# A change to a kernel

A Trainium2 kernel in raw Bass. Each change is traced through the code before it is run; then its result is given, and at the end why.

## The inputs

The reference program's inputs, by name, type and shape:

~~~text
x: float32 [6250, 512]
src: int32 [100000]
dst: int32 [100000]
node_vec1: float32 [6250, 1]
L0_gnn_W1: float32 [512, 8]
L0_gnn_b1: float32 [8]
L0_gnn_gamma: float32 [8]
L0_gnn_beta: float32 [8]
L0_gnn_W2: float32 [8, 512]
L0_gnn_b2: float32 [512]
L0_ffn_w_gate: float32 [1408, 512]
L0_ffn_w_up: float32 [1408, 512]
L0_ffn_w_down: float32 [512, 1408]
L1_gnn_alpha: float32 []
L1_gnn_W: float32 [512, 512]
L1_gnn_b: float32 [512]
L1_ffn_switch_w: float32 [16, 512]
L1_ffn_switch_b: float32 [16]
L1_ffn_expert_w: float32 [16, 512, 512]
L1_ffn_expert_b: float32 [16, 512]
~~~

## The kernel

This version passes the check below. Parts that the changes do not touch are left out, as marked.

~~~python
import concourse.bass as bass
from concourse import mybir
from contextlib import ExitStack
F32 = mybir.dt.float32
F32R = mybir.dt.float32r
BF16 = mybir.dt.bfloat16
F16 = mybir.dt.float16
I32 = mybir.dt.int32
I16 = mybir.dt.int16
U32 = mybir.dt.uint32
ALU = mybir.AluOpType
ACT = mybir.ActivationFunctionType
AX = mybir.AxisListType.X
ds = bass.ds
P = 128
N = 6250
D = 512
DK = D // P
NT = -(-N // P)
# ... lines 20 to 22 left out
EB = 7
EP = 112
C = EB * EP
U = 20
COLS = 4
V = 8
VS = 4
CU = -(-C // U)
CV = C // V
CX = C + U - 1
BY_U = -(-(1 << 16) // U)
assert all(n * BY_U >> 16 == n // U for n in range(C + 2 * U))
Q = 4
CQ = C // Q
FAR = NT * P
H = 8
H3 = 3 * H
HX = 32
F = 1408
FB = F // P
# ... lines 43 to 50 left out
class Steps:
    def __init__(self, eng, sem):
        self.eng, self.sem, self.n, self.i, self.per = eng, sem, 0, None, 0
    def body(self, i, per, first=0):
        self.i, self.per, self.start, self.k = i - first, per, self.n, 0
    def end(self, times):
        assert self.k == self.per, (self.k, self.per)
        self.n, self.i = self.start + times * self.per, None
    def step(self, ins):
        ins.then_inc(self.sem, 1)
        if self.i is None:
            self.n += 1
            self.eng.wait_ge(self.sem, self.n)
        else:
            self.k += 1
            self.eng.wait_ge(self.sem, self.i * self.per + (self.start + self.k))
def bc(ap, shape):
    return ap.to_broadcast(list(shape))
# ... lines 69 to 98 stand in the diff
def chunk_at(nc, first, b, k, size):
    at = nc.s_assert_within(first + b * U + k, 0, CX - size, skip_runtime_bounds_check_because=
                            "first + units * U <= CX, as block A computes the ranges")
    return ds(at, size)
def build_unit(nc, dve, t, ranges, dstT, tiota, onehot, msg, rest, mstage, split, ready, used, msg_ready):
    c0, units, rows, before = tile_range(dve, ranges, t, (0, 1, 2, 3))
    with dve.Fori(0, units) as b:
        dve.wait_ge(msg_ready, rows + b * (U // VS))
        dve.wait_ge(used, before + b + 1)
        at = chunk_at(nc, c0, b, 0, U)
        hi, mid, lo = (mstage[:, :, j * H:(j + 1) * H] for j in range(3))
        nc.vector.tensor_copy(hi, msg[:, at, :]).then_inc(split, 1)
        dve.wait_ge(split, (before + b) * 3 + 1)
        nc.vector.tensor_tensor(rest[:], msg[:, at, :], hi, ALU.subtract).then_inc(split, 1)
        dve.wait_ge(split, (before + b) * 3 + 2)
        nc.vector.tensor_copy(mid, rest[:]).then_inc(split, 1)
        dve.wait_ge(split, (before + b) * 3 + 3)
        nc.vector.tensor_tensor(lo, rest[:], mid, ALU.subtract)
        nc.vector.tensor_tensor(onehot[:], bc(tiota[:].unsqueeze(1), (P, U, P)),
                                bc(dstT[:, at].unsqueeze(2), (P, U, P)), ALU.is_equal).then_inc(ready, 1)
        dve.wait_ge(ready, before + b + 1)
def sum_rows(nc, pe, t, ranges, mstage, identb, zerob, acc, onehot, ready, used):
    units, before = tile_range(pe, ranges, t, (1, 3))
    nc.tensor.matmul(acc, identb[:], zerob[:, 0:H3], start=True, stop=False)
    with pe.Fori(0, units) as b:
        pe.wait_ge(ready, before + b + 1)
        for k in range(U):
            last = nc.tensor.matmul(acc, onehot[:, k, :], mstage[:, k, :], start=False, stop=False)
        last.then_inc(used, 1)
    return nc.tensor.matmul(acc, identb[:], zerob[:, 0:H3], start=False, stop=True)
def sum_columns(nc, pe, t, ranges, own, mstage, identb, zerob, acc, onehot, ready, used):
    units, before = tile_range(pe, ranges, t, (1, 3))
    for j in range(COLS):
        nc.tensor.matmul(acc[j * HX:(j + 1) * HX, :], own if j == 0 else zerob[:], identb[:], start=True, stop=False)
    with pe.Fori(0, units) as b:
        pe.wait_ge(ready, before + b + 1)
        for k in range(U):
            j = k % COLS
            last = nc.tensor.matmul(acc[j * HX:j * HX + H3, :], mstage[:, k, :], onehot[:, k, :], start=False, stop=False)
        last.then_inc(used, 1)
    for j in range(COLS):
        last = nc.tensor.matmul(acc[j * HX:(j + 1) * HX, :], zerob[:], identb[:], start=False, stop=True)
    return last
GROUPS = ((0, 1, 2, 3), (4, 5, 6))
def groups(loop, part):
# ... lines 144 to 166 left out
    def group(i, g, after, before):
        def beside(*place):
            if before is not None:
                run(behind.get(place, ()), *before)
            if after is not None:
                run(ahead.get(place, ()), *after)
# ... lines 173 to 181 left out
    for place in sorted(ahead):
        run(ahead[place], 0, 0)
# ... lines 184 to 192 left out
    for place in sorted(behind):
        run(behind[place], G - 1, 1)
# ... lines 195 to 205 left out
def program(nc, x, src, dst, node_vec, W1, b1, gamma, beta, W2, b2, w_gate, w_up, w_down,
            alpha, Wg, bg, switch_w, switch_b, expert_w, expert_b, out):
    with ExitStack() as whole:
        def sb(ctx, name, shape, dt):
            return ctx.enter_context(nc.sbuf_tensor(name, shape, dt))
        def pb(ctx, name, shape, dt):
            return ctx.enter_context(nc.psum_tensor(name, shape, dt))
        stage_sems = []
        def sem(name):
            stage_sems.append(nc.alloc_semaphore(name=name))
            return stage_sems[-1]
# ... lines 217 to 222 left out
        whole.enter_context(nc.allow_non_contiguous_dma(reason="small vectors and tables"))
        extremes = dram("extremes", (2, C), F32)
        units_row = dram("units_row", (1, 3, CQ), I32)
        lasts = dram("lasts", (1, NT), F32)
        expert_rows = dram("expert_rows", (SLOTS + P, D), F32)
        y_rows = dram("y_rows", (SLOTS, D), F32)
        z_rows = dram("z_rows", (NT * P, D), F32)
        hid1_rows = dram("hid1_rows", (NT * P, H), F32)
        hid2_rows = dram("hid2_rows", (NT * P, H), F32)
        x2_rows = dram("x2_rows", (NT * P, D), F32)
        xn2_rows = dram("xn2_rows", (NT * P, 2 * D), F16)
        wd_rows = dram("wd_rows", (FB, P, 2, D), F32)
# ... lines 235 to 249 stand in the diff
            "span var std degs degs_std fence span_ps spanr row_ps ranges pool hid1 stored ".split())}
        x_in = [sem(f"a_x_in{k}") for k in range(G)]
        with ExitStack() as ctx:
            src_em = sb(ctx, "src_em", [EP, EB * P], I32)
            dst_em = sb(ctx, "dst_em", [EP, EB * P], I32)
            src_f = sb(ctx, "src_f", [EP, EB * P], F32)
            dst_f = sb(ctx, "dst_f", [EP, EB * P], F32)
            hi_i = sb(ctx, "hi_i", [EP, EB * P], I32)
            hi_f = sb(ctx, "hi_f", [EP, EB, P], F32)
            lohi_i = sb(ctx, "lohi_i", [P, 3, C], I32)
            lo_f = sb(ctx, "lo_f", [P, C], F32)
            hiT_f = sb(ctx, "hiT_f", [P, C], F32)
# ... lines 262 to 267 left out
            rowi = sb(ctx, "rowi", [1, 3, NT], I32)
            w1 = sb(ctx, "w1", [P, DK, H], F32)
# ... lines 270 to 273 left out
            var = sb(ctx, "var", [P, G], F32)
# ... lines 275 to 280 left out
            h1 = sb(ctx, "h1", [P, NT, H], F32)
            HU = 14
            HG = C // (G * HU)
# ... lines 284 to 289 left out
            block = ctx.enter_context(nc.Block())
            @block.sync
            def _(sp):
# ... lines 293 to 302 left out
                with sp.Fori(1, G - 1) as i:
# ... lines 304 to 315 left out
                sp.dma_start(hid1_rows.rearrange("(t p) f -> p t f", p=P), hid[:]).then_inc(s["stored"], 16)
                sp.wait_ge(s["stored"], 16)
            @block.gpsimd
            def _(pool):
# ... lines 320 to 332 left out
                nc.gpsimd.memset(dstT[:, C:CX], FAR).then_inc(s["const"], 1)
            @block.vector
            def _(dve):
# ... lines 336 to 403 left out
                with dve.Fori(0, G) as i:
# ... lines 405 to 410 left out
                    dve.sem_inc(s["fence"], 1)
# ... lines 412 to 415 left out
                    nc.vector.tensor_copy(sig[:, 0:1], var[:, 0:1]).then_inc(s["var"], 1)
                    for m in range(2):
                        histogram(i, m)
                    dve.wait_ge(s["std"], i + 1)
# ... lines 420 to 437 left out
            def _(act):
# ... lines 439 to 443 left out
                with act.Fori(0, G) as i:
                    act.wait_ge(s["var"], i + 1)
                    nc.scalar.activation(rs[:, :, 0], var[:], ACT.Sqrt).then_inc(s["std"], 1)
# ... lines 447 to 457 left out
                    nc.scalar.copy(h1[:, ds(i * G, G), :].rearrange("p a b -> p (a b)"), pH[:, 0:G * H]).then_inc(s["h_used"], 1)
# ... lines 459 to 461 left out
            def _(pe):
# ... lines 463 to 484 left out
                def layer1(i, k):
# ... lines 486 to 488 left out
                    for c in range(DK):
                        last = nc.tensor.matmul(pH[:, k * H:(k + 1) * H], xT[:, k % 2, c * P:(c + 1) * P], w1[:, c, :],
# ... lines 491 to 498 left out
                with pe.Fori(0, G) as i:
# ... lines 500 to 505 left out
                        layer1(i, k)
                        if k % 2 == 0:
                            histogram(i, 2 + k // 2)
                    for m in range(2 + -(-G // 2), HG):
                        histogram(i, m)
                nc.tensor.matmul(pD[:, 0:NT], identb[:], zeros[:], start=False, stop=True).then_inc(s["hist"], 1)
        ffn = whole.enter_context(ExitStack())
        wgu = [sb(ffn, f"wgu_{n}", [P, 2 * FB, DK, P], F32R) for n in ("hi", "lo")]
        msg = sb(ffn, "msg", [P, CX, H], F32)
        onehot = sb(ffn, "onehot", [P, U, P], BF16)
# ... lines 516 to 530 stand in the diff
            wdraw = sb(ctx, "wdraw", [P, FB, P], F32)
            wdq = sb(ctx, "wdq", [P, 2, FB, P], F32)
            wdT = sb(ctx, "wdT", [P, 2, FB, P], F32R)
            sc = sb(ctx, "sc", [P, 3, FB], F32)
            vec = sb(ctx, "vec", [P, 3, H], F32)
            agg = sb(ctx, "agg", [P, NT, H], F32)
            sq = sb(ctx, "sq", [P, NT, H], F32)
            mean = sb(ctx, "mean", [P, NT], F32)
            var = sb(ctx, "bvar", [P, NT], F32)
            rstd = sb(ctx, "rstd", [P, NT], F32)
            nw = sb(ctx, "bnw", [P, NT], F32)
            rest = sb(ctx, "rest", [P, 2, NT * H], F32)
            sig = sb(ctx, "bsig", [P, 1], F32)
            zeros = sb(ctx, "zeros", [P, D], F32)
            units = sb(ctx, "units", [1, 3, CQ], I32)
            ext = sb(ctx, "ext", [1, 2, C], F32)
            ur = sb(ctx, "ur", [1, 5, CQ], F32)
            tr = sb(ctx, "tr", [1, 6, NT], F32)
            ti = sb(ctx, "ti", [1, 2, NT], I32)
# ... lines 550 to 552 left out
            block = ctx.enter_context(nc.Block())
            @block.sync
            def _(sp):
                sp.wait_ge(s["zero"], 1)
                with sp.Fori(0, (SLOTS + P) // P) as i:
                    sp.dma_start(expert_rows[ds(i * P, P), :], zeros[:]).then_inc(s["zeroed"], 16)
                rest_rows = (SLOTS + P) % P
                sp.dma_start(expert_rows[SLOTS + P - rest_rows:SLOTS + P, :], zeros[0:rest_rows, :]).then_inc(s["zeroed"], 16)
                sp.dma_start(ext[0:1, :, :], extremes.rearrange("(a m) c -> a m c", a=1)).then_inc(s["ext_in"], 16)
                sp.dma_start(tr[0:1, 0, :], lasts).then_inc(s["ext_in"], 16)
                for j, v in enumerate((b1, gamma, beta)):
                    sp.dma_start(vec[:, j, :], v.partition_broadcast(P)).then_inc(s["small_in"], 16)
                with sp.Fori(0, FB) as i:
                    for j, w in enumerate((w_gate, w_up)):
                        wait_alone(sp, s["wq"], i * 2 + (j + 1), s["fence_sp"])
                        sp.dma_start(wraw[:, j, :, :].rearrange("p a b -> p (a b)"), w[ds(i * P, P), :]).then_inc(w_in[j], 16)
                with sp.Fori(0, DK) as i:
                    wait_alone(sp, s["d_wq"], i + 1, s["fence_sp"])
                    sp.dma_start(wdraw[:].rearrange("p a b -> p (a b)"), w_down[ds(i * P, P), :]).then_inc(wd_in, 16)
                    wait_alone(sp, s["d_lo"], (i + 1) * 3 + 1, s["fence_sp"])
                    for j in range(2):
                        sp.dma_start(wd_rows[:, :, j, ds(i * P, P)].rearrange("b f o -> f b o"),
                                     wdT[:, j, :, :].bitcast(F32)).then_inc(s["d_out"], 16)
                    wait_alone(sp, s["d_out"], (i + 1) * 32, s["fence_sp"])
                sp.wait_ge(s["tables"], 1)
                sp.dma_start(units_row, units[:]).then_inc(s["tables_out"], 16)
                sp.wait_ge(s["tables_out"], 16)
                sp.wait_ge(s["zeroed"], ((SLOTS + P) // P + 1) * 16)
                sp.wait_ge(s["hid2"], 1)
                sp.dma_start(hid2_rows.rearrange("(t p) f -> p t f", p=P), hid[:]).then_inc(s["stored"], 16)
                sp.wait_ge(s["stored"], 16)
# ... lines 584 to 590 stand in the diff
                own = Steps(dve, s["dve"])
                own.step(nc.vector.memset(zeros[:], 0.0))
                dve.sem_inc(s["zero"], 1)
                dve.sem_inc(s["wq"], 2)
                dve.sem_inc(s["d_wq"], 1)
                def quantize(w, q, n):
                    full = (P, n, P)
                    scale, over, under = (sc[:, j, 0:n] for j in range(3))
                    own.step(nc.vector.tensor_reduce(scale, w, AX, ALU.add, apply_absolute_value=True))
                    own.step(nc.vector.tensor_scalar(scale, scale, 1.0 / P, EPS, ALU.mult, ALU.add))
# ... lines 601 to 606 left out
                with dve.Fori(0, FB) as i:
                    own.body(i, 14)
                    for j in range(2):
                        dve.wait_ge(w_in[j], (i + 1) * 16)
                        quantize(wraw[:, j], [wq[:, j, 0], wq[:, j, 1]], DK).then_inc(s["wq"], 1)
                        dve.wait_ge(s["wq"], i * 2 + (j + 3))
                    for j in range(2):
                        dve.wait_ge(s["hi"], i * 2 + (j + 1))
                        at = wgu[1][:, ds(i + j * FB, 1)].rearrange("p a b c -> p (a b) c")
                        hi = wgu[0][:, ds(i + j * FB, 1)].rearrange("p a b c -> p (a b) c").bitcast(F32)
                        nc.vector.tensor_tensor(at, pW[j][:], hi, ALU.subtract).then_inc(s["lo_done"], 1)
                own.end(FB)
                with dve.Fori(0, DK) as i:
                    own.body(i, 7)
                    dve.wait_ge(wd_in, (i + 1) * 16)
                    quantize(wdraw[:], [wdq[:, 0], wdq[:, 1]], FB).then_inc(s["d_wq"], 1)
                    dve.wait_ge(s["d_wq"], i + 2)
                    for m in range(3):
                        g = slice(4 * m, min(4 * m + 4, FB))
                        dve.wait_ge(s["d_hi"], i * 3 + (m + 1))
                        nc.vector.tensor_tensor(wdT[:, 1, g, :], pW[m % 2][:, 0:g.stop - g.start, :],
                                                wdT[:, 0, g, :].bitcast(F32), ALU.subtract).then_inc(s["d_lo"], 1)
                own.end(DK)
                dve.wait_ge(s["ext_in"], 32)
# ... lines 631 to 642 left out
                dve.sem_inc(s["tables"], 1)
                own.step(nc.vector.tensor_copy(tiota[:], iota[:]))
                with dve.Fori(0, NT) as t:
                    own.body(t, 1)
                    build_unit(nc, dve, t, ranges, dstT, tiota, onehot, msg, mrest, mstage, s["split"], s["onehot"], s["used"], s["msg"])
                    dve.wait_ge(s["agg"], t + 1)
                    own.step(nc.vector.tensor_scalar_add(tiota[:], tiota[:], float(P)))
                    nc.vector.tensor_reduce(agg[:, ds(t, 1), :].rearrange("p a b -> p (a b)"),
                                            acc.rearrange("p (a f) -> p f a", f=H), AX, ALU.add).then_inc(s["agg_used"], 1)
                own.end(NT)
                dve.wait_ge(s["agg_used"], NT + 1)
                dve.wait_ge(s["small_in"], 48)
                full = (P, NT, H)
# ... lines 656 to 659 left out
                tt(agg[:], agg[:], hid[:], ALU.add)
                tt(agg[:], agg[:], per_node(dinv), ALU.mult)
                tt(agg[:], agg[:], b1_, ALU.add)
                own.step(nc.vector.tensor_reduce(mean[:], agg[:], AX, ALU.add))
                own.step(nc.vector.tensor_scalar_mul(mean[:], mean[:], 1.0 / H))
                tt(agg[:], agg[:], per_node(mean), ALU.subtract)
                tt(sq[:], agg[:], agg[:], ALU.mult)
                own.step(nc.vector.tensor_reduce(var[:], sq[:], AX, ALU.add))
                own.step(nc.vector.tensor_scalar(var[:], var[:], 1.0 / H, EPS, ALU.mult, ALU.add))
                nc.vector.memset(sig[:], 0.0).then_inc(s["var"], 1)
                dve.wait_ge(s["std"], 1)
                newton(nc, own, rstd[:], var[:], nw[:])
                tt(agg[:], agg[:], per_node(rstd), ALU.mult)
                tt(agg[:], agg[:], gamma_, ALU.mult)
                tt(agg[:], agg[:], beta_, ALU.add)
                own.step(nc.vector.tensor_scalar_max(agg[:], agg[:], 0.0))
                tt(hid[:], agg[:], per_node(dinv), ALU.mult)
                dve.sem_inc(s["hid2"], 1)
                own.step(nc.vector.memset(own3[:], 0.0))
                split3(nc, own, own3, hid, rest)
                for j in range(3):
                    own.step(nc.vector.tensor_copy(own3[:, :, H3 + j], degroot[:]))
                    if j < 2:
                        own.step(nc.vector.tensor_tensor(degroot[:], degroot[:], own3[:, :, H3 + j], ALU.subtract))
            @block.scalar
            def _(act):
                with act.Fori(0, FB) as i:
                    for j in range(2):
                        act.wait_ge(s["ps"], i * 2 + (j + 1))
                        nc.scalar.copy(wgu[0][:, ds(i + j * FB, 1)].rearrange("p a b c -> p (a b) c"), pW[j][:]).then_inc(s["hi"], 1)
                with act.Fori(0, DK) as i:
                    act.wait_ge(s["d_wq"], i + 2)
                    for m in range(3):
                        g = slice(4 * m, min(4 * m + 4, FB))
                        act.wait_ge(s["d_ps"], i * 3 + (m + 1))
                        nc.scalar.copy(wdT[:, 0, g, :], pW[m % 2][:, 0:g.stop - g.start, :]).then_inc(s["d_hi"], 1)
                act.wait_ge(s["var"], 1)
                nc.scalar.activation(rstd[:], var[:], ACT.Sqrt).then_inc(s["std"], 1)
            @block.tensor
            def _(pe):
                pe.sem_inc(s["used"], 1)
                pe.sem_inc(s["agg_used"], 1)
                pe.sem_inc(s["lo_done"], 2)
                with pe.Fori(0, FB) as i:
                    for j in range(2):
                        pe.wait_ge(s["wq"], i * 2 + (j + 3))
                        pe.wait_ge(s["lo_done"], i * 2 + (j + 1))
                        for k in range(DK):
                            last = nc.tensor.transpose(pW[j][:, k, :], wq[:, j, 0, k, :], ident[:])
                        last.then_inc(s["ps"], 1)
                pe.wait_ge(s["lo_done"], 2 * FB + 2)
                pe.sem_inc(s["d_lo"], 1)
                with pe.Fori(0, DK) as i:
                    pe.wait_ge(s["d_wq"], i + 2)
                    for m in range(3):
                        pe.wait_ge(s["d_lo"], i * 3 + (1 if m < 2 else 2))
                        for k in range(4 * m, min(4 * m + 4, FB)):
                            last = nc.tensor.transpose(pW[m % 2][:, k - 4 * m, :], wdq[:, 0, k, :], ident[:])
                        last.then_inc(s["d_ps"], 1)
                with pe.Fori(0, NT) as t:
                    pe.wait_ge(s["agg_used"], t + 1)
                    sum_rows(nc, pe, t, ranges, mstage, identb, zerob, acc, onehot,
# ... lines 722 to 731 stand in the diff
        wd_in = [sem(f"c_wd_in{j}") for j in range(2)]
        with ExitStack() as ctx:
            xr = sb(ctx, "xr", [P, G, D], F32)
            xn = sb(ctx, "xn", [P, 2, D], F32)
            xT = [sb(ctx, f"xT{g}", [P, 2, DK, len(ks) * P], F32R) for g, ks in enumerate(GROUPS)]
            hT = sb(ctx, "hT", [P, 2, 2, 4 * P], F32R)
            sil = sb(ctx, "sil", [P, 4 * P], F32)
            wd = sb(ctx, "wd", [P, 2, 2, D], F32R)
            w2b = sb(ctx, "w2b", [P, D], F32)
            own_rows = sb(ctx, "own_rows", [P, 4, HX], BF16)
# ... lines 742 to 754 left out
            aggT = sb(ctx, "aggT", [P, 4, P], F32)
            st = part("statistics", 4, 6)
            mv = part("mean and variance", 2, 4, 2)
            var = part("variance", 2, 4)
# ... lines 759 to 762 left out
            pA = pb(ctx, "pAc", [P, 512], F32)
            pB = pb(ctx, "pB", [P, DK, P], F32)
            pB_flat = pB[:].rearrange("p a b -> p (a b)")
            acc = pA[:, 0:P]
            block = ctx.enter_context(nc.Block())
            SMALL_IN = (3 * COLS + 3 + 2) * 16
            def before_tile(eng, name, i, k, n):
                if not isinstance(i, int) or i * G + k >= n:
                    eng.wait_ge(s[name], i * G + (k - n + 1))
            def steps_before(i, g, f):
# ... lines 773 to 779 stand in the diff
                def load_x(i, k):
                    last = isinstance(i, int) and i * G + k == NT - 1
                    rows = LAST if last else P
                    sp.dma_start(xr[0:rows, k, :], x[ds((i * G + k) * P, rows), :]).then_inc(x_in[k], 16)
                full = (NT - 1) * P
                sp.wait_ge(s["nv_clear"], 1)
                for j in range(COLS):
                    for m in range(3):
                        at = j * HX + m * H
                        sp.dma_start(w2b[at:at + H, :], W2).then_inc(s["small_in"], 16)
                for m in range(3):
                    sp.dma_start(w2b[H3 + m:H3 + m + 1, :], b2.rearrange("(a n) -> a n", a=1)).then_inc(s["small_in"], 16)
                sp.dma_start(nv[:, 0:NT - 1], node_vec[0:full, :].rearrange("(t p) a -> p (t a)", p=P)).then_inc(s["small_in"], 16)
                sp.dma_start(nv[0:LAST, NT - 1:NT], node_vec[full:N, :]).then_inc(s["small_in"], 16)
                for k in range(G):
                    load_x(0, k)
                def gate(i, g, f):
                    step, slot = steps_before(i, g, f), (g * FB + f) % 2
                    wait_alone(sp, s["down"], step + 1, s["fence_sp"])
                    sp.dma_start(wd[:, slot, :, :].bitcast(F32), wd_rows[f]).then_inc(wd_in[slot], 16)
                def rows(i, k, j):
                    T = i * G + k
                    wait_alone(sp, s["x2"], T + 2, s["fence_sp"])
                    sp.dma_start(x2_rows[ds(T * P, P), :], xr[:, k, :]).then_inc(x2_out[k], 16)
                    wait_alone(sp, s["row_lo"], T + 2, s["fence_sp"])
                    sp.dma_start(xn2_rows[ds(T * P, P), :], pair[:].rearrange("p a b -> p (a b)")).then_inc(row_out, 16)
                    wait_alone(sp, row_out, T * 16 + 16, s["fence_sp"])
                    sp.sem_inc(s["row_stored"], 1)
                    if not isinstance(i, int) or i < G - 1:
                        wait_alone(sp, x2_out[k], (i + 1) * 16, s["fence_sp"])
                        load_x(i + 1, k)
                groups(sp.Fori, Part(gate=gate, rows=rows))
# ... lines 812 to 814 left out
            def _(pe):
                for n in ("used", "silu", "hmul", "xT_lo"):
                    pe.sem_inc(s[n], 1)
                pe.sem_inc(s["down"], 2)
                pe.wait_ge(s["small_in"], SMALL_IN)
                def sums(i, k, j):
                    T = i * G + k
                    wait_alone(pe, s["own_rows"], T + 1, s["fence_pe"])
                    if not (isinstance(i, int) and i == 0 and k == 0):
                        wait_alone(pe, s["aggT"], T, s["fence_pe"])
                    sum_columns(nc, pe, T, ranges, own_rows[:, j, :], mstage, identb, zerob, acc, onehot,
                                s["onehot"], s["used"]).then_inc(s["agg"], 1)
                def layer1(i, k, j):
                    T = i * G + k
                    wait_alone(pe, s["relu"] if j else s["xT_lo"], T if j else T + 1, s["fence_pe"])
                    wait_alone(pe, s["aggT"], T + 1, s["fence_pe"])
                    nc.tensor.matmul(pB_flat, aggT[:, j, :], w2b[:], start=True, stop=True).then_inc(s["conv"], 1)
                def turn(i, k, j):
                    T = i * G + k
                    wait_alone(pe, s["xn"], T + 1, s["fence_pe"])
                    wait_alone(pe, s["xT_lo"], T + 1, s["fence_pe"])
# ... lines 836 to 838 left out
                def hidden(ps, i, g, f, which):
                    hi, lo = (w[:, which * FB + f] for w in wgu)
                    x_hi, x_lo = xT[g][:, 0], xT[g][:, 1]
                    n = len(GROUPS[g]) * P
                    terms = [(w, v, c) for c in range(DK) for w, v in ((hi, x_hi), (hi, x_lo), (lo, x_hi))]
# ... lines 844 to 846 left out
                def gate(i, g, f):
                    if f == 0:
                        wait_alone(pe, s["xT_lo"], i * G + (GROUPS[g][-1] + 2), s["fence_pe"])
                    wait_alone(pe, s["silu"], steps_before(i, g, f) + 1, s["fence_pe"])
                    hidden(pG, i, g, f, 0).then_inc(s["gate_ps"], 1)
                def up(i, g, f):
                    wait_alone(pe, s["hmul"], steps_before(i, g, f) + 1, s["fence_pe"])
                    hidden(pU, i, g, f, 1).then_inc(s["up_ps"], 1)
                def down(i, g, f):
                    step = steps_before(i, g, f)
                    slot = (g * FB + f) % 2
                    if f == 0:
                        wait_alone(pe, s["x2"], i * G + GROUPS[g][0] + 1, s["fence_pe"])
                    wait_alone(pe, wd_in[slot], (i * FB + ((g * FB + f) // 2 + 1)) * 16, s["fence_pe"])
                    wait_alone(pe, s["h_lo"], step + 2, s["fence_pe"])
# ... lines 862 to 869 left out
            def _(act):
# ... lines 871 to 874 left out
                def sums(i, k, j):
                    T = i * G + k
                    act.wait_ge(s["agg"], T + 1)
                    before_tile(act, "conv", i, k, 3)
                    nc.scalar.copy(aggT[:, j, :], acc).then_inc(s["aggT"], 1)
                def layer1(i, k, j):
                    T = i * G + k
                    act.wait_ge(s["conv"], T + 1)
# ... lines 883 to 886 left out
                    nc.scalar.activation(xn[:, j % 2, :], pB_flat, ACT.Relu, scale=dinv[:, ds(T, 1)]).then_inc(s["relu"], 1)
                def scale(i, g):
                    n = len(GROUPS[g])
                    act.wait_ge(s["var"], i * 2 + (g + 1))
                    nc.scalar.activation(rs[:, 0, 0:n, 0], var[:, 0, 0:n], ACT.Sqrt).then_inc(s["std"], 1)
# ... lines 892 to 912 left out
                def scale_rows(i, g):
                    n = len(GROUPS[g])
                    act.wait_ge(s["var2"], i * 2 + (g + 1))
                    nc.scalar.activation(rs[:, 1, 0:n, 0], var[:, 1, 0:n], ACT.Sqrt).then_inc(s["std2"], 1)
# ... lines 917 to 928 left out
            def _(dve):
# ... lines 930 to 932 left out
                nc.vector.memset(nv[:], 0.0).then_inc(s["nv_clear"], 1)
                def build(i, k, j):
                    T = i * G + k
                    before_tile(dve, "agg", i, k, 3)
                    nc.vector.tensor_copy(own_rows[:, j, :], own3[:, ds(T, 1), :].rearrange("p a b -> p (a b)")).then_inc(s["own_rows"], 1)
                    build_unit(nc, dve, T, ranges, dstT, tiota, onehot, msg, mrest, mstage, s["split"], s["onehot"], s["used"], s["msg"])
                    own.step(nc.vector.tensor_scalar_add(tiota[:], tiota[:], float(P)))
                def layer1(i, k, j):
                    T = i * G + k
                    if isinstance(i, int) and i == 0:
                        dve.wait_ge(s["small_in"], SMALL_IN)
                    dve.wait_ge(s["relu"], T + 1)
# ... lines 945 to 947 left out
                def stats_of(g, m, ready):
# ... lines 949 to 952 left out
                    dve.sem_inc(s["fence_dve"], 1)
# ... lines 954 to 956 left out
                    own.step(nc.vector.tensor_scalar_add(var[:, m, 0:len(ks)], mv[:, m, 0:len(ks), 1], EPS))
                    dve.sem_inc(ready, 1)
                def scales_of(g, m, done):
                    n = len(GROUPS[g])
                    newton(nc, own, rs[:, m, 0:n, 0], var[:, m, 0:n], spare4[:, 0:n])
# ... lines 962 to 964 left out
                def stats(i, g):
                    dve.wait_ge(s["x1"], i * G + (GROUPS[g][-1] + 1))
                    dve.wait_ge(s["xT_lo"], i * G + (GROUPS[g][0] + 1))
                    stats_of(g, 0, s["var"])
                def scale(i, g):
                    dve.wait_ge(s["std"], i * 2 + (g + 1))
# ... lines 971 to 990 left out
                    stats_of(g, 1, s["var2"])
                def scale_rows(i, g):
                    dve.wait_ge(s["std2"], i * 2 + (g + 1))
                    scales_of(g, 1, s["rs2"])
                def rows(i, k, j):
                    T = i * G + k
                    dve.wait_ge(s["row_hi"], T + 1)
                    nc.vector.tensor_tensor(pair[:, 1, :], xn[:, j % 2, :], pair[:, 0, :], ALU.subtract).then_inc(s["row_lo"], 1)
                groups(dve.Fori, Part(build=build, layer1=layer1, stats=stats, scale=scale, turn=turn, up=up,
                                      residual=residual, scale_rows=scale_rows, rows=rows,
# ... lines 1001 to 1006 stand in the diff
            "const wT_ps wT scaled aT_ps aT conv x3 var std rs xf xT_ps xT logits lg_done lg expd onehot cum placed "
            "z normed scatter scattered stores stored dve pool".split())}
        landed = [[sem(f"d_landed{h}_{k}") for k in range(Q)] for h in range(4)]
        route = whole.enter_context(ExitStack())
        gidx = sb(route, "gidx", [P, NT], I32)
        pkeep = sb(route, "pkeep", [P, NT], F32)
        with ExitStack() as ctx:
            agg = sb(ctx, "agg3", [P, NT + 1, D], F32)
            rows = sb(ctx, "rows", [P, 4, Q, 2 * D], F16)
            units = sb(ctx, "units3", [1, 3, CQ], I32)
            idx = sb(ctx, "idx3", [P, 4, Q], I32)
# ... lines 1018 to 1020 left out
            dstF = sb(ctx, "dstF", [P, C], F32)
# ... lines 1022 to 1041 left out
            var = sb(ctx, "dvar", [P, G], F32)
# ... lines 1043 to 1054 left out
            sidx = sb(ctx, "sidx", [P, G], I32)
# ... lines 1056 to 1063 left out
            block = ctx.enter_context(nc.Block())
# ... lines 1065 to 1072 left out
            def third(loop, tile, early, late, enter, leave):
# ... lines 1074 to 1076 left out
                def body(i):
                    fixed = isinstance(i, int)
                    for k in range(G):
                        place = 0
# ... lines 1081 to 1102 left out
            def plan(**step):
                def table(places):
# ... lines 1105 to 1129 left out
            def _(pool):
# ... lines 1131 to 1138 left out
                def issue(u, h):
                    wait_alone(pool, s["rows_used"], u + 1, s["fence"])
                    nc.gpsimd.tensor_copy(idx[:, h, :], srcT[:, ds(u * Q, Q)]).then_inc(s["idx"], 1)
                    wait_alone(pool, s["idx"], u + 1, s["fence"])
                    for k in range(Q):
                        nc.gpsimd.indirect_dma_start(
                            rows[:, h, k, :], None, xn2_rows,
                            bass.IndirectOffsetOnAxis(ap=idx[:, h, k:k + 1], axis=0)).then_inc(landed[h][k], 16)
                def drain(h, times):
                    for k in range(Q):
                        pool.wait_ge(landed[h][k], times * 16)
# ... lines 1150 to 1160 left out
                def finish(i, k):
                    T = i * G + k
                    wait_alone(pool, s["normed"], T + 1, s["fence"])
# ... lines 1164 to 1168 left out
            def _(sp):
                sp.dma_start(units[:], units_row).then_inc(s["tables_in"], 16)
                sp.dma_start(wg[:], Wg.rearrange("(m p) d -> p m d", p=P)).then_inc(s["w_in"], 16)
                sp.dma_start(bgb[:], bg.partition_broadcast(P)).then_inc(s["small_in"], 16)
                sp.dma_start(alp[:], alpha.partition_broadcast(P)).then_inc(s["small_in"], 16)
                sp.dma_start(sw[:], switch_w).then_inc(s["small_in"], 16)
                sp.dma_start(swb[:], switch_b.partition_broadcast(P)).then_inc(s["small_in"], 16)
                def load(i, k):
                    T = i * G + k
                    wait_alone(sp, s["x3"], T + 1, s["fence_sp"])
# ... lines 1179 to 1181 left out
                def finish(i, k):
                    T = i * G + k
                    wait_alone(sp, s["z"], T + 1, s["fence_sp"])
                    sp.dma_start(z_rows[ds(T * P, P), :], zb[:, k % 2, :]).then_inc(s["stores"], 16)
                    wait_alone(sp, s["stores"], T * 16 + 16, s["stored"])
                third(sp.Fori, ((1, load), (0, None), (0, None)), *plan(finish=finish), lambda i: None, lambda: None)
            @block.tensor
            def _(pe):
# ... lines 1190 to 1196 left out
                pe.wait_ge(s["small_in"], 64)
# ... lines 1198 to 1213 left out
                with pe.Fori(0, CQ // 4) as i:
                    for h in range(4):
# ... lines 1216 to 1218 left out
                        wait_alone(pe, s["rows_ready"], u + 1, s["fence_pe"])
                        with pe.Fori(0, tiles) as k:
                            wait_alone(pe, s["oh_ready"], visits + k + 1, s["fence_pe"])
                            wait_alone(pe, s["added"], value(pe, free), s["fence_pe"])
                            visit(h)
                            pe.reg_mov(free, visits + k + 3)
                def turn_sums(i, k):
                    T = i * G + k
                    wait_alone(pe, s["scaled"], T + 1, s["fence_pe"])
                    wait_alone(pe, s["aT"], T + before(k), s["fence_pe"])
# ... lines 1229 to 1231 left out
                def convolve(i, k):
                    T = i * G + k
                    wait_alone(pe, s["aT"], T + (1 + FREE), s["fence_pe"])
                    wait_alone(pe, s["x3"], T + before(k), s["fence_pe"])
                    for c in range(DK):
                        last = nc.tensor.matmul(pW[k % 2][:], aT[:, k % 2, c, :], wgT[:, c, :], start=(c == 0), stop=(c == DK - 1))
                    last.then_inc(s["conv"], 1)
                def turn(i, k):
                    T = i * G + k
                    wait_alone(pe, s["xf"], T + 1, s["fence_pe"])
                    wait_alone(pe, s["xT"], T + before(k), s["fence_pe"])
# ... lines 1243 to 1245 left out
                def logits(i, k):
                    T = i * G + k
                    wait_alone(pe, s["xT"], T + (1 + FREE), s["fence_pe"])
                    if k == 0:
                        wait_alone(pe, s["lg"], i + 1, s["fence_pe"])
# ... lines 1251 to 1254 left out
                def cumulate(i, _):
                    wait_alone(pe, s["onehot"], i + 1, s["fence_pe"])
# ... lines 1257 to 1263 left out
            def _(act):
# ... lines 1265 to 1271 left out
                def sums_out(i, k):
                    T = i * G + k
                    act.wait_ge(s["aT_ps"], T + (1 + FREE))
                    act.wait_ge(s["conv"], T + before(k))
                    nc.scalar.copy(aT[:, k % 2], pT[k % 2][:]).then_inc(s["aT"], 1)
                def stats(i, _):
                    act.wait_ge(s["var"], i + 1)
                    nc.scalar.activation(rs[:, 0, :], var[:], ACT.Sqrt).then_inc(s["std"], 1)
# ... lines 1280 to 1294 left out
                def finish(i, k):
                    T = i * G + k
                    act.wait_ge(s["placed"], i + 1)
                    wait_alone(act, s["stored"], T + before(k), s["fence_act"])
# ... lines 1299 to 1306 left out
            def _(dve):
# ... lines 1308 to 1311 left out
                dve.sem_inc(s["stored"], FREE)
# ... lines 1313 to 1317 left out
                dve.wait_ge(s["small_in"], 64)
# ... lines 1319 to 1328 left out
                def add_pending(v):
                    wait_alone(dve, s["mm_done"], v + 2, s["fence_dve"])
                    wait_alone(dve, s["added"], v + 2, s["fence_dve"])
# ... lines 1332 to 1334 left out
                with dve.Fori(0, CQ // 4) as i:
                    for h in range(4):
# ... lines 1337 to 1339 left out
                        with dve.Fori(0, tiles) as k:
                            tile = within(first + k, NT - 1)
                            wait_alone(dve, s["mm_done"], value(dve, made), s["fence_dve"])
# ... lines 1343 to 1352 left out
                wait_alone(dve, s["added"], visits + tiles + 2, s["fence_dve"])
                def scale(i, k):
                    T = i * G + k
                    wait_alone(dve, s["aT_ps"], T + before(k), s["fence_dve"])
                    nc.vector.tensor_scalar(scaled[:, k % 2, :], agg_at(T), invdeg[:, ds(T, 1)], None,
                                            ALU.mult).then_inc(s["scaled"], 1)
                def residual(i, k):
                    T = i * G + k
                    wait_alone(dve, s["loaded"], T + 1, s["fence_dve"])
# ... lines 1362 to 1365 left out
                    wait_alone(dve, s["conv"], T + (1 + FREE), s["fence_dve"])
# ... lines 1367 to 1369 left out
                def stats(i, _):
                    dve.sem_inc(s["fence_dve"], 1)
# ... lines 1372 to 1375 left out
                    dve.sem_inc(s["var"], 1)
                def scales(i, _):
                    wait_alone(dve, s["std"], i + 1, s["fence_dve"])
# ... lines 1379 to 1383 left out
                def routes(i, _):
                    wait_alone(dve, s["logits"], i * G + (G + FREE), s["fence_dve"])
# ... lines 1386 to 1395 left out
                    dve.sem_inc(s["onehot"], 1)
                def place(i, _):
                    c = [col[:, j, :] for j in range(8)]
                    at = ds(i * G, G)
                    wait_alone(dve, s["cum"], i + 1, s["fence_dve"])
                    wait_alone(dve, s["scattered"], i * G + FREE, s["fence_dve"])
                    for k in range(G):
                        own.step(nc.vector.tensor_tensor(base[:, k + 1, :], pC[:, (G + k) * NX:(G + k + 1) * NX], base[:, k, :], ALU.add))
                    own.step(nc.vector.tensor_tensor(w16[:], pC[:, 0:G * NX].rearrange("p (a b) -> p a b", b=NX), base[:, 0:G, :], ALU.add))
                    nc.vector.tensor_copy(base[:, 0, :], base[:, G, :])
                    own.step(nc.vector.tensor_tensor(w16[:], w16[:], oh16[:], ALU.mult))
                    own.step(nc.vector.tensor_reduce(c[0], w16[:], AX, ALU.add))
                    own.step(nc.vector.tensor_scalar(c[1], c[0], float(CAP), None, ALU.is_le))
                    own.step(nc.vector.scalar_tensor_tensor(c[2], rt[:], float(CAP), c[0], ALU.mult, ALU.add))
                    own.step(nc.vector.tensor_scalar_add(c[2], c[2], -1.0))
                    nc.vector.tensor_tensor(gidx[:, at], c[2], c[1], ALU.mult)
                    own.step(nc.vector.tensor_scalar(c[3], c[2], trash[:], None, ALU.subtract))
                    own.step(nc.vector.tensor_tensor(c[3], c[3], c[1], ALU.mult))
                    nc.vector.tensor_scalar(sidx[:], c[3], trash[:], None, ALU.add)
                    wait_alone(dve, s["expd"], i + 1, s["fence_dve"])
                    own.step(nc.vector.tensor_reduce(c[4], ex[:], AX, ALU.add))
                    own.step(nc.vector.reciprocal(c[4], c[4]))
                    own.step(nc.vector.tensor_mul(c[5], c[4], c[1]))
                    nc.vector.tensor_copy(pkeep[:, at], c[5])
                    own.step(nc.vector.tensor_sub(c[6], c[4], c[5]))
                    own.step(nc.vector.tensor_mul(c[7], c[6], rs[:, 0, :]))
                    nc.vector.tensor_copy(fin[:, 0:2, :], rs[:])
                    nc.vector.tensor_scalar_add(fin[:, 2, :], c[7], 1.0)
                    own.step(nc.vector.tensor_mul(fin[:, 3, :], c[6], rs[:, 1, :]))
                    dve.sem_inc(s["placed"], 1)
# ... lines 1426 to 1429 left out
        s = {n: sem("e_" + n) for n in (
            "y_free y_stored wT_ps wT xT_ps xT y y_ps fence_sp fence_pe fence_dve".split())}
        w_in = [sem(f"e_w_in{j}") for j in range(2)]
        b_in = [sem(f"e_b_in{j}") for j in range(2)]
        r_in = [sem(f"e_r_in{j}") for j in range(ET)]
        y_out = [sem(f"e_y_out{j}") for j in range(ET)]
        with ExitStack() as ctx:
# ... lines 1437 to 1448 left out
            def _(sp):
# ... lines 1450 to 1459 left out
                with sp.Fori(0, NX // 2) as i:
                    for j in range(2):
                        e = i * 2 + j
                        for m, n in enumerate(sizes):
                            wait_alone(sp, s["xT_ps"], e * ET + (ET + m + 1), s["fence_sp"])
                            load_rows((e + 1) % NX, m)
                            wait_alone(sp, s["y"], e * ET + (m + 3), s["fence_sp"])
# ... lines 1467 to 1478 left out
            def _(pe):
# ... lines 1480 to 1483 left out
                with pe.Fori(0, NX // 2) as i:
                    for j in range(2):
                        e = i * 2 + j
                        wait_alone(pe, w_in[j], (i + 1) * 16, s["fence_pe"])
                        for c in range(DK):
                            wait_alone(pe, s["wT"], e * DK + (c + 1), s["fence_pe"])
# ... lines 1490 to 1492 left out
                        def product(m):
                            n = sizes[m]
                            wait_alone(pe, s["xT"], e * ET + (m + 3), s["fence_pe"])
                            if m == 0:
                                wait_alone(pe, s["wT"], e * DK + (DK + 2), s["fence_pe"])
                            wait_alone(pe, s["y"], e * ET + (m + 1), s["fence_pe"])
# ... lines 1499 to 1502 left out
                        for m, n in enumerate(sizes):
                            wait_alone(pe, r_in[m], (e + 1) * 16, s["fence_pe"])
                            wait_alone(pe, s["xT"], e * ET + (m + 1), s["fence_pe"])
# ... lines 1506 to 1512 left out
            def _(act):
# ... lines 1514 to 1527 left out
            def _(dve):
                with dve.Fori(0, NX // 2) as i:
                    for j in range(2):
                        e = i * 2 + j
                        wait_alone(dve, b_in[j], (i + 1) * 16, s["fence_dve"])
                        for m, n in enumerate(sizes):
                            wait_alone(dve, s["y_ps"], e * ET + (m + 1), s["fence_dve"])
                            dve.sem_inc(s["y_free"], 1)
                            wait_alone(dve, s["y_stored"], e * ET + (m + 1), s["fence_dve"])
                            nc.vector.tensor_tensor(ye[0:n, m, :], pY[m % 2][0:n, :], be[0:n, j, :], ALU.add).then_inc(s["y"], 1)
        next_stage()
        s = {n: sem("f_" + n) for n in "idx fence fence_sp fence_dve done out_free".split()}
        y_in, z_in, o_out = ([sem(f"f_{n}{k}") for k in range(G)] for n in ("y_in", "z_in", "o_out"))
        with ExitStack() as ctx:
            idx = sb(ctx, "idx4", [P, G], I32)
# ... lines 1543 to 1547 left out
            def _(pool):
                with pool.Fori(0, G) as i:
                    wait_alone(pool, s["done"], i * G + 1, s["fence"])
                    nc.gpsimd.tensor_copy(idx[:], gidx[:, ds(i * G, G)]).then_inc(s["idx"], 1)
                    wait_alone(pool, s["idx"], i + 1, s["fence"])
                    for k in range(G):
                        nc.gpsimd.indirect_dma_start(yl[:, k, :], None, y_rows,
                                                     bass.IndirectOffsetOnAxis(ap=idx[:, k:k + 1], axis=0)).then_inc(y_in[k], 16)
            @block.sync
            def _(sp):
                def load(i, k):
                    sp.dma_start(zl[:, k, :], z_rows[ds((i * G + k) * P, P), :]).then_inc(z_in[k], 16)
                def store(i, k, rows=P):
                    wait_alone(sp, s["done"], i * G + (k + 2), s["fence_sp"])
# ... lines 1562 to 1575 left out
            def _(dve):
                dve.sem_inc(s["done"], 1)
                dve.sem_inc(s["out_free"], G)
                with dve.Fori(0, G) as i:
                    for k in range(G):
                        T = i * G + k
                        wait_alone(dve, y_in[k], (i + 1) * 16, s["fence_dve"])
                        wait_alone(dve, z_in[k], (i + 1) * 16, s["fence_dve"])
                        wait_alone(dve, s["out_free"], T + 1, s["fence_dve"])
# ... lines 1585 to 1628 left out
~~~

## The check

Each version is built for the chip and then run in the instruction-level simulator with its race detector on. The run must end, and the outputs must be finite and agree with the reference within bounds. A version can fail by a data race, a semaphore race, a deadlock, NaN or inf, wrong values, a read of memory that it has not written, or a refusal by the build. The simulator fills memory that was never written with NaN and refuses most reads of bytes that still belong to an earlier tile. The race detector takes semaphore waits and drains, with what follows from them, as order. Queue order serves between TensorE's matmuls and transposes, except in the row-tile case below; on another engine it does not order a compute instruction's write after an earlier compute instruction's read, whatever the distance. It also counts as data races, when nothing orders them, two engines on one PSUM bank and 32-partition quadrant, reads included; two matmuls from different row tiles of one tiling mode into one bank and quadrant; and two Pool instructions in which different Q7 cores both read or both write the same 16 partitions, the cores being counted from each operand's start partition. A wait on an engine's compute instruction covers its earlier compute instructions. Most reads of SBUF or PSUM bytes last written under another tensor's name are refused, padding included.

## Change 1, to the kernel above

~~~diff
--- before.py
+++ after.py
@@ -69,30 +69,17 @@
 def wait_alone(eng, sem, value, fence):
     eng.wait_ge(sem, value)
     eng.sem_inc(fence, 1)
-def gather_units(nc, pool, table, srcT, idx, stage, msg, landed, idx_ready, msg_ready, fence):
-    def issue(u, h):
-        nc.gpsimd.tensor_copy(idx[:, h, :], srcT[:, ds(u * V, V)]).then_inc(idx_ready, 1)
-        pool.wait_ge(idx_ready, u + 1)
-        pool.sem_inc(fence, 1)
-        for k in range(V):
-            nc.gpsimd.indirect_dma_start(
-                stage[:, h, k, :], None, table,
-                bass.IndirectOffsetOnAxis(ap=idx[:, h, k:k + 1], axis=0)).then_inc(landed[h][k], 16)
-    def place(u, h, times):
-        for k in range(V):
-            pool.wait_ge(landed[h][k], times * 16)
-        pool.sem_inc(fence, 1)
-        nc.gpsimd.tensor_copy(msg[:, ds(u * V, V), :], stage[:, h, :, :]).then_inc(msg_ready, V // VS)
-        pool.wait_ge(msg_ready, (u + 1) * (V // VS))
-    issue(0, 0)
-    with pool.Fori(0, CV // 2 - 1) as i:
-        issue(i * 2 + 1, 1)
-        place(i * 2, 0, i + 1)
-        issue(i * 2 + 2, 0)
-        place(i * 2 + 1, 1, i + 1)
-    issue(CV - 1, 1)
-    place(CV - 2, 0, CV // 2)
-    place(CV - 1, 1, CV // 2)
+def gather_units(nc, pool, table, srcT, msg, landed, msg_ready):
+    def arrived(u):
+        pool.wait_ge(landed[u % 2], (u // 2 + 1) * V * 16)
+        pool.sem_inc(msg_ready, V // VS)
+    for u in range(CV):
+        for c in range(u * V, (u + 1) * V):
+            nc.gpsimd.indirect_dma_start(msg[:, c, :], None, table,
+                                         bass.IndirectOffsetOnAxis(ap=srcT[:, c:c + 1], axis=0)).then_inc(landed[u % 2], 16)
+        if u > 0:
+            arrived(u - 1)
+    arrived(CV - 1)
 def tile_range(eng, ranges, t, rows):
     top = {0: (0, C - 1), 1: (1, CU + 1), 2: (1, C // VS + U // VS), 3: (0, NT * (CU + 1))}
     return [eng.value_load(ranges[0:1, j, ds(t, 1)], min_val=top[j][0], max_val=top[j][1]) for j in rows]
@@ -235,15 +222,16 @@
         ident = sb(whole, "ident", [P, P], F32)
         identb = sb(whole, "identb", [P, P], BF16)
         iota = sb(whole, "iota", [P, P], F32)
-        srcT = sb(whole, "srcT", [P, C], I16)
+        srcT = sb(whole, "srcT", [P, C], I32)
         dstT = sb(whole, "dstT", [P, CX], I16)
         ranges = sb(whole, "ranges", [1, 4, NT], I32)
         dinv = sb(whole, "dinv", [P, NT], F32)
         invdeg = sb(whole, "invdeg", [P, NT], F32)
-        hid = sb(whole, "hid", [P, NT, H], F32)
-        own3 = sb(whole, "own3", [P, NT, HX], BF16)
-        degroot = sb(whole, "degroot", [P, NT], F32)
         zerob = sb(whole, "zerob", [P, HX], BF16)
+        convs = whole.enter_context(ExitStack())
+        hid = sb(convs, "hid", [P, NT, H], F32)
+        own3 = sb(convs, "own3", [P, NT, HX], BF16)
+        degroot = sb(convs, "degroot", [P, NT], F32)
         s = {n: sem("a_" + n) for n in (
             "ext_out const cleared src_in dst_in w1_in stats xn xT_ps xT h_ps h_used "
             "dve lists_f lists_ps lists_used lo_hi ol oh hist_used hist "
@@ -516,15 +504,13 @@
         mstage = sb(ffn, "mstage", [P, U, H3], BF16)
         mrest = sb(ffn, "mrest", [P, U, H], F32)
         tiota = sb(ffn, "tiota", [P, P], F32)
-        idx = sb(ffn, "idx", [P, 2, V], I32)
-        stage = sb(ffn, "stage", [P, 2, V, H], F32)
         next_stage()
         s = {n: sem("b_" + n) for n in (
-            "tables tables_out zero zeroed ext_in fence fence_sp small_in wq ps hi lo_done dve idx msg onehot used agg agg_used var std hid2 stored "
+            "tables tables_out zero zeroed ext_in fence fence_sp small_in wq ps hi lo_done dve msg onehot used agg agg_used var std hid2 stored "
             "split d_wq d_ps d_hi d_lo d_out".split())}
         w_in = [sem(f"b_w_in{j}") for j in range(2)]
         wd_in = sem("b_wd_in")
-        landed = [[sem(f"b_landed{h}_{k}") for k in range(V)] for h in range(2)]
+        landed = [sem(f"b_landed{h}") for h in range(2)]
         with ExitStack() as ctx:
             wraw = sb(ctx, "wraw", [P, 2, DK, P], F32)
             wq = sb(ctx, "wq", [P, 2, 2, DK, P], F32)
@@ -584,7 +570,7 @@
             @block.gpsimd
             def _(pool):
                 nc.gpsimd.memset(msg[:, C:CX, :], 0.0)
-                gather_units(nc, pool, hid1_rows, srcT, idx, stage, msg, landed, s["idx"], s["msg"], s["fence"])
+                gather_units(nc, pool, hid1_rows, srcT, msg, landed, s["msg"])
                 pool.sem_inc(s["msg"], U // VS)
             @block.vector
             def _(dve):
@@ -722,10 +708,10 @@
                              s["onehot"], s["used"]).then_inc(s["agg"], 1)
         next_stage()
         s = {n: sem("c_" + n) for n in (
-            "small_in nv_clear idx msg fence fence_sp fence_pe fence_dve onehot used split agg own_rows aggT conv relu "
+            "small_in nv_clear msg fence fence_sp fence_pe fence_dve onehot used split agg own_rows aggT conv relu "
             "x1 var std rs xn xT_ps xT_hi xT_lo gate_ps up_ps silu hmul h_hi h_lo down x2 var2 std2 rs2 "
             "xn2 row_hi row_lo row_stored dve".split())}
-        landed = [[sem(f"c_landed{h}_{k}") for k in range(V)] for h in range(2)]
+        landed = [sem(f"c_landed{h}") for h in range(2)]
         x_in = [sem(f"c_x_in{k}") for k in range(G)]
         x2_out = [sem(f"c_x2_out{k}") for k in range(G)]
         row_out = sem("c_row_out")
@@ -773,7 +759,7 @@
                 return i * (2 * FB) + (g * FB + f)
             @block.gpsimd
             def _(pool):
-                gather_units(nc, pool, hid2_rows, srcT, idx, stage, msg, landed, s["idx"], s["msg"], s["fence"])
+                gather_units(nc, pool, hid2_rows, srcT, msg, landed, s["msg"])
                 pool.sem_inc(s["msg"], U // VS)
             @block.sync
             def _(sp):
@@ -1001,6 +987,7 @@
                                       enter=lambda i: own.body(i, 2 * (3 + 6) * 2 + G, 1),
                                       leave=lambda: own.end(G - 2)))
         ffn.close()
+        convs.close()
         next_stage()
         s = {n: sem("d_" + n) for n in (
             "tables_in w_in small_in idx fence fence_sp fence_pe fence_dve fence_act rows_ready rows_used oh_ready mm_done added loaded loads "
~~~

### Trace

1. The diff, hunk by hunk.
 - `gather_units`: the `idx` and `stage` buffers, Pool's two `tensor_copy` instructions, the fence and the 16 `landed` semaphores leave. Two `landed` semaphores remain, and each DMA writes `msg[:, c, :]` directly with offsets from `srcT[:, c:c + 1]`.
 - `srcT` goes from I16 to I32. `hid`, `own3` and `degroot` move into the stack `convs`, after `zerob`.
 - Block B setup: `idx` and `stage` are no longer allocated. The semaphore `idx` goes, and `landed` becomes a list of two.
 - Block B Pool: new call, with `nc.gpsimd.memset(msg[:, C:CX, :], 0.0)` still before it.
 - Block C: same semaphore changes and call, reading `hid2_rows`.
 - Before block D: `convs.close()`.

2. Sizes. C = 7 * 112 = 784, V = 8, CV = 98, U = 20, VS = 4, CX = 803. Each unit u issues 8 DMAs of shape [128, 8] fp32. The columns run from 0 to 783, so no DMA touches the padding columns 784 to 802.

3. Can a `landed` wait be met by the wrong DMAs? At u = 0, eight DMAs go on `landed[0]`. At u = 1, eight go on `landed[1]`, then `arrived(0)` waits for `landed[0] >= 128`, which is all that was issued there. Unit 2 is issued only after that wait. In the middle, at u = 50, `arrived(49)` waits for `landed[1] >= 25 * 128 = 3200`, and units 1, 3, ..., 49 are 25 units. At the end `arrived(97)` waits for 49 * 128 = 6272 with 49 odd units issued. The Trainium skill's DMA page warns about two DMAs in flight on one semaphore when a wait expects part of the increments. Here every wait expects the whole sum, so every DMA of the unit has landed.

4. Do the `msg` counts still match the readers? `arrived` adds V // VS = 2, so 98 units give 196, and the final `pool.sem_inc(s["msg"], U // VS)` gives 201. The old copies added the same 2, and the tail is the same as before. `build_unit` waits for `rows + b * 5`. Pool never waits for DVE in either call, so no cycle arises.

5. Is DVE ordered after the gathered bytes? DMA completion meets Pool's wait, Pool's sequencer then performs `sem_inc`, and DVE waits on it. For columns 0 to 783 the increment follows a completion wait, so this chain holds without a Pool compute instruction.

6. Are the offsets legal and written? The old offset buffer `idx` was I32, and `srcT` is now I32 with a [128, 1] slice per DMA, the same shape as before. The instruction that fills `srcT` stands in left-out lines of block A. Nothing in B or C writes `srcT`, and block D's `nc.gpsimd.tensor_copy(idx[:, h, :], srcT[...])` becomes an I32 to I32 copy of values below 6250, which is exact.

7. DMA order in DRAM. `hid1_rows` is stored with `sp.wait_ge(s["stored"], 16)` at the end of block A, and `hid2_rows` likewise at the end of B. In block C the gathers overwrite `msg` columns read by DVE in block B. Those DVE reads precede the matmuls counted by `s["agg"]`, on which DVE waits before leaving the tile loop, and the block is then left.

8. Space. `srcT` grows by 784 * 2 = 1568 bytes. `idx` returns 64 and `stage` 512, so B and C grow by 992 bytes. In D, `convs` returns 1568 + 3136 + 196 = 4900 bytes. No total can be formed with the left-out allocations. The printed lines of D use `dinv` and `invdeg`, not `hid`, `own3` or `degroot`; `convs` closes after `ffn`, which was opened later, so the nesting is kept.

9. What went with the removed Pool copies? The old `place` did `nc.gpsimd.tensor_copy(msg[...], ...).then_inc(msg_ready, V // VS)` and then waited. That increment was attached to a Pool engine instruction behind the padding memset, so a wait on it covered the memset as well. The old `idx` copy with `idx_ready` did this too. Both are gone.

10. What now orders `nc.gpsimd.memset(msg[:, C:CX, :], 0.0)` before DVE? It has no `then_inc`. After it come DMA starts, waits on DMA semaphores, and `pool.sem_inc`. The DMAs report their own data, not the memset. The Trainium skill's PSUM page states that a sequencer-only increment waits only for earlier instructions to be dispatched, and is no completion signal. So `pool.sem_inc(s["msg"], U // VS)` does not cover the memset either.

11. Does DVE read those columns in block B? `chunk_at` takes 20 columns from `c0 + b * U`, and a range that reaches column 783 is rounded up to whole units. With c0 = 770, say, one unit reads 770 to 789, six of them padding. The wait for more than 196 on `msg` exists for such units, and both `tensor_copy(hi, msg[:, at, :])` and the subtraction read them. A final range whose length is an exact multiple of 20 avoids it. In real time the memset ends long before, so its values would be right, but no semaphore edge or drain connects it to the DVE read.

12. Block C reads the same padding, but a block boundary lies between it and the memset, under the same tensor name. No padding read there is new.

13. Weighing. The gather counts, index dtype and buffer lifetimes close. The remaining fault is the Pool memset of the padding against DVE's read in block B: the write lost the only completion increments behind it. The doubt is whether the detector accepts the later Pool `sem_inc` or the Pool-issued DMAs as covering the memset. A build refusal for space is possible but not shown. The forecast is a data race on `msg[:, 784:803, :]` in block B.

Verdict before the run: it fails with a data race (chance of passing: 35 in 100).

### Result

The version failed with a data race.

~~~text
RaceCondition: Single-core race (core 0)
READ(msg) without proper synchronization with prior op WRITE(msg) which is Pool instruction #15, but this READ is only synchronized with Pool instructions through #14.
Prior Instruction I-1031 :  PL Memset out=[dt.float32@msg_set+6272:[[6424, 128], [1, 152]]] mode=Const constant=0 
Current Instruction I-3889 : DVE TensorCopy out=[dt.bfloat16@mstage_set:[[480, 128], [24, 20], [1, 8]]] in=[dt.float32@msg_set:R[DVE_tmp_3898][[6424, 128], [1, 160]]]  update:S[b_split]++1
~~~

## Trying a fix

Steps 9 to 11 found this fault: Pool instruction #15 is the padding `memset`, and the `hi` copy counted by `b_split` reads `msg` synchronized only through #14. Completion must be waited for before the first `msg` increment, as the old copies did; block C has no such memset.

~~~diff
--- before.py
+++ after.py
@@ -507,5 +507,5 @@
         next_stage()
         s = {n: sem("b_" + n) for n in (
-            "tables tables_out zero zeroed ext_in fence fence_sp small_in wq ps hi lo_done dve msg onehot used agg agg_used var std hid2 stored "
+            "tables tables_out zero zeroed ext_in fence fence_sp small_in wq ps hi lo_done dve pad msg onehot used agg agg_used var std hid2 stored "
             "split d_wq d_ps d_hi d_lo d_out".split())}
         w_in = [sem(f"b_w_in{j}") for j in range(2)]
@@ -570,5 +570,6 @@
             @block.gpsimd
             def _(pool):
-                nc.gpsimd.memset(msg[:, C:CX, :], 0.0)
+                nc.gpsimd.memset(msg[:, C:CX, :], 0.0).then_inc(s["pad"], 1)
+                pool.wait_ge(s["pad"], 1)
                 gather_units(nc, pool, hid1_rows, srcT, msg, landed, s["msg"])
                 pool.sem_inc(s["msg"], U // VS)
~~~

The memset raises `pad` on completion and Pool waits for it, so every later `pool.sem_inc` on `msg` follows the write and DVE's wait inherits that order. The `msg` counts of 196 and 201 stay. One semaphore is added where change 1 removed more. The remaining risk is a second fault hidden so far, in block C or D or in the left-out line that fills `srcT`; none shows in the printed code. Chance of passing: 87 in 100.

The patched version passed the check.

The run confirms the cure under the check, though the patched version was not run on a chip. "before the first `msg` increment" asks for too much: likely, by the left-out `rows` values, a wait just before the final `pool.sem_inc(s["msg"], U // VS)` would serve, an untested place. The chosen wait gives up only the overlap of the memset with issuing the first gathers. The direct gathers stay.

## Why change 1 failed

The deciding rule comes from the check, "A wait on an engine's compute instruction covers its earlier compute instructions", and from the Trainium skill's PSUM page on sequencer-only increments. Before the change, Pool's wait on `idx_ready` after the first `idx` copy protected the padding. On a chip the padding is needed only after the gathers, long after a small memset. Whether it ever goes wrong there is unclear and not run.

The trace in hindsight. The forecast was right, and by the real cause. Steps 9 to 11 decided it, and they hold. One detail of step 8 is not borne out: the printed lines of D use `invdeg`, but none of them names `dinv`. The forecast does not rest on it. The recount agrees: 98 units give 196 and then 201 on `msg`, the last `landed` wait is 49 * 128 = 6272, and B and C grow by 1568 - 576 = 992 bytes. The result settles step 13's doubt: neither the later Pool `sem_inc` nor the Pool-issued DMAs cover the memset. It also shows that the build accepts the kernel. Steps 6 and 8 rested partly on left-out lines, the fill of `srcT` and the space total. The patched version keeps those parts and passed.

To carry over. When instructions whose completion was waited for leave an engine's program, look for every earlier access of that engine without its own increment, such as a padding memset, and find which completion wait or drain still covers it before another engine's conflicting access. A bare `sem_inc` or a DMA's completion does not stand in for it.
